# A change to a kernel

A Trainium2 kernel in raw Bass. Each change is traced through the code before it is run; then its result is given, and at the end why.

## The inputs

From the reference program:

~~~python
kernel_name = 'mk_seq_preln_d2_jaxref_r8_1499e8'
~~~

The reference program's inputs, by name, type and shape:

~~~text
L0_attn_hidden_states: float32 [4, 1024, 128]
L0_attn_wq: float32 [128, 128]
L0_attn_bq: float32 [128]
L0_attn_wk: float32 [128, 128]
L0_attn_bk: float32 [128]
L0_attn_wv: float32 [128, 128]
L0_attn_bv: float32 [128]
L0_attn_wo: float32 [128, 128]
L0_attn_bo: float32 [128]
L0_attn_wfq: float32 [128, 128]
L0_attn_bfq: float32 [128]
L0_attn_wfg: float32 [128, 128]
L0_attn_bfg: float32 [128]
L0_attn_up: float32 [16, 1, 8]
L0_attn_uz: float32 [16, 1, 8]
L0_ffn_gate_w: float32 [64, 128]
L0_ffn_gate_b: float32 [64]
L0_ffn_w1: float32 [64, 88, 128]
L0_ffn_w2: float32 [64, 128, 88]
L0_ffn_w3: float32 [64, 88, 128]
L0_ffn_ws1: float32 [176, 128]
L0_ffn_ws2: float32 [128, 176]
L0_ffn_ws3: float32 [176, 128]
L1_attn_ln1_g: float32 [128]
L1_attn_ln1_b: float32 [128]
L1_attn_wq: float32 [128, 128]
L1_attn_wk: float32 [128, 128]
L1_attn_wv: float32 [128, 128]
L1_attn_wo: float32 [128, 128]
L1_attn_bo: float32 [128]
L1_attn_ln2_g: float32 [128]
L1_attn_ln2_b: float32 [128]
L1_attn_w_ff1: float32 [128, 512]
L1_attn_b_ff1: float32 [512]
L1_attn_w_ff2: float32 [512, 128]
L1_attn_b_ff2: float32 [128]
L1_attn_w_d: float32 [128, 128]
L1_attn_b_d: float32 [128]
L1_ffn_router_w: float32 [8, 128]
L1_ffn_gate_w: float32 [8, 128, 256]
L1_ffn_gate_b: float32 [8, 256]
L1_ffn_up_w: float32 [8, 128, 256]
L1_ffn_up_b: float32 [8, 256]
L1_ffn_down_w: float32 [8, 256, 128]
L1_ffn_down_b: float32 [8, 128]
~~~

## The kernel

This version passes the check below. Parts that the changes do not touch are left out, as marked.

~~~python
from contextlib import ExitStack
import concourse.bass as bass
from concourse import mybir
F32 = mybir.dt.float32
F32R = mybir.dt.float32r
BF16 = mybir.dt.bfloat16
I32 = mybir.dt.int32
U32 = mybir.dt.uint32
ALU = mybir.AluOpType
ACT = mybir.ActivationFunctionType
X_AXIS = mybir.AxisListType.X
P = 128
D = 128
B, S = 4, 1024
NT = B * S // P
TB = S // P
# ... lines 17 to 21 left out
START = 1
# ... lines 23 to 25 left out
    def __init__(self, eng, sem, base=0, alone=False):
        self.eng, self.sem, self.base, self.alone, self.n = eng, sem, base, alone, 0
# ... lines 28 to 37 left out
def project_batches(nc, t, sem, ps):
    ctx = ExitStack()
    with ctx:
        def sb(name, shape, dt=F32):
            return ctx.enter_context(nc.sbuf_tensor(name, shape, dt))
# ... lines 43 to 48 left out
        stats = sb("stats", [P, TB, 6])
        mv = sb("mv", [P, TB, 2])
# ... lines 51 to 64 left out
        loaded, st_own, own, rst, trd, turned, xts, act, pe = (sem("p1_" + n) for n in (
# ... lines 66 to 121 left out
        def _(dve):
# ... lines 123 to 132 left out
            def normalise(b):
                dve.wait_ge(rst, b + 1)
                for i in range(TB):
                    last = dve.tensor_scalar(xn[:, i, :], X[:, b * TB + i, :], mv[:, i, 0:1],
                                             rstd[:, i:i + 1], ALU.subtract, ALU.mult)
                last.then_inc(trd, 1)
# ... lines 139 to 280 left out
def attend(nc, t, sem, ps):
    ctx = ExitStack()
    with ctx:
        def sb(name, shape, dt=F32):
            return ctx.enter_context(nc.sbuf_tensor(name, shape, dt))
        STEPS = 16
# ... lines 287 to 311 left out
        FIRST = sorted(halves(0, "Q", 0) + halves(0, "K", 0) + maxima(0.1, 0) + halves(8.2, "Q", 1, 1)
# ... lines 313 to 326 left out
        NF, NE = len(FIRST), len(batch_events(False))
# ... lines 328 to 381 left out
        def _(e):
            def turned(b, kind, u, c):
                return START + (b * NG + u) * 4 + (2 if kind == "K" else 0) + c + 1
            def event(b, ev, n):
# ... lines 386 to 407 left out
                else:
# ... lines 409 to 412 left out
                    src = {"Q": qrow, "K": krow, "M": mrow}[kind]
# ... lines 414 to 418 left out
            def score_step(b, n):
                g, hf, kt, pair = n // 32, n // 16 % 2, n // 2 % 8, n % 2
# ... lines 421 to 428 left out
            def values_step(b, k):
                g, hf, kt = k // STEPS, k // 8 % 2, k % 8
# ... lines 431 to 549 left out
E0, K0, CAP, I0 = 64, 6, 64, 88
SI = 2 * I0
# ... lines 552 to 559 left out
def normalise_chunk(dve, out, src, mv, c):
    for k in range(CH):
        tile = c * CH + k
        last = dve.tensor_scalar(out[:, k, :], src[:, tile, :], mv[:, 0, bass.ds(tile, 1)],
                                 mv[:, 1, bass.ds(tile, 1)], ALU.subtract, ALU.mult)
    return last
def finish_stats(dve, s, stats, mv, tmp, n):
# ... lines 567 to 569 left out
    s.done(dve.tensor_scalar(mv[:, 0, :], mv[:, 0, :], 0.5, None, ALU.mult))
# ... lines 571 to 573 left out
    s.do(dve.tensor_tensor(mv[:, 1, :], tmp[:, 0, :], tmp[:, 1, :], ALU.add))
STATS_STEPS = 7
def output_projection(nc, t, sem, ps):
    ctx = ExitStack()
    with ctx:
        def sb(name, shape, dt=F32):
            return ctx.enter_context(nc.sbuf_tensor(name, shape, dt))
        wo, bo = sb("wo0", [P, D]), sb("bo0", [P, D])
        ctile = sb("ctile", [P, 2, CH, D])
        cT = sb("ctxTt", [P, 2, CH * P])
        stats, tmp = sb("stats3", [P, NT, 6]), sb("tmp3", [P, 2, NT])
        X, att, mv = t["X"], t["att"], t["mv"]
        loaded, biased, taken, turned, turned_sb, proj, added, own, varr = (sem("p3_" + n) for n in (
            "loaded", "x_biased", "ctx_taken", "turned", "turned_copied", "projected", "added",
            "dve_steps", "var_ready"))
        block = ctx.enter_context(nc.Block())
        @block.sync
        def _(sp):
            for counter in (turned, added):
# ... lines 593 to 598 stand in the diff
            with pool.Fori(0, NC) as c:
                pool.tensor_tensor(X[:, bass.ds(c * CH, CH), :], X[:, bass.ds(c * CH, CH), :],
                                   bo[:].unsqueeze(1).broadcast_to([P, CH, D]), ALU.add).then_inc(biased, 1)
            pool.wait_ge(own, STATS_STEPS)
            pool.tensor_tensor(mv[:, 1, :], mv[:, 1, :], t["neg_half"][:, 0:NT], ALU.pow).then_inc(varr, 1)
            pool.wait_ge(varr, 1)
        @block.scalar
        def _(a):
            def take(c, i):
                a.activation(ctile[:, i, :, :], att[:, bass.ds(c * CH, CH), :], ACT.Copy).then_inc(taken, 1)
            def body(c, i, first, last):
# ... lines 610 to 613 left out
                a.activation(cT[:, i, :], ps[i][:], ACT.Copy).then_inc(turned_sb, 1)
# ... lines 615 to 617 left out
        def _(e):
            e.wait_ge(loaded, 32)
# ... lines 620 to 624 left out
            def body(c, i, first, last_chunk):
                if not last_chunk:
                    turn(c + 1, 1 - i)
                e.wait_ge(turned_sb, c + 1)
                if not first:
                    e.wait_ge(added, START + c - 1)
                for k in range(CH):
                    last = e.matmul(ps[2 + i][:, k * D:(k + 1) * D], cT[:, i, k * P:(k + 1) * P], wo[:],
# ... lines 633 to 637 left out
        def _(dve):
            def statistics(c):
                for k in range(CH):
                    dve.bn_stats(stats[:, c * CH + k, :], X[:, c * CH + k, :]).then_inc(t["stat_sem"], 1)
            def body(c, i, first, last):
                dve.wait_ge(proj, c + 1)
                dve.wait_ge(biased, c + 1)
                xc = X[:, bass.ds(c * CH, CH), :]
                dve.tensor_tensor(xc, xc, ps[2 + i][:].rearrange("p (k d) -> p k d", k=CH),
                                  ALU.add).then_inc(added, 1)
                if not first:
                    dve.wait_ge(added, START + c)
                    statistics(c - 1)
            chunks(dve, body)
            dve.wait_ge(added, START + NC)
# ... lines 653 to 667 stand in the diff
        sc = sb("gsc", [P, CH, E0])
        sel, rep, mask = sb("sel", [P, CH, E0]), sb("rep", [P, CH, E0]), sb("mask", [P, CH, E0])
        top = sb("top", [P, CH, 8])
        keyrow = sb("keyrow", [P, CH, E0])
        zero = sb("gzero", [P, E0])
# ... lines 673 to 680 stand in the diff
        rows = t["rows"].rearrange("(c k p) r -> c p k r", k=CH, p=P)
        DVE_STEPS = 9 + 3 * CH
        FIRST = 1
        @block.sync
# ... lines 685 to 694 stand in the diff
                    sp.wait_ge(own, FIRST + (c + 1) * DVE_STEPS)
                    sp.dma_start(rows[c], xrow[:, i, :, :]).then_inc(stored, 16)
            sp.wait_ge(stored, START + 16 * NC)
        @block.scalar
        def _(a):
            def exponentials(c, i):
                a.wait_ge(own, FIRST + c * DVE_STEPS + 2)
                a.activation(xrow[:, i, :, D:D + E0], sc[:], ACT.Exp).then_inc(ex, 1)
            def body(c, i, first, last):
                a.wait_ge(up, c + 1)
                a.wait_ge(hrd, START + c)
                a.activation(silu[:], t["bank23"][0:I0, :], ACT.Silu).then_inc(sil, 1)
                if not last:
                    exponentials(c + 1, 1 - i)
            exponentials(0, 0)
# ... lines 710 to 716 stand in the diff
                    last = e.transpose(ps[0][:, k * P:(k + 1) * P], xrow[:, i, k, 0:D], t["ident"][:])
                last.then_inc(turned, 1)
            def gate(c, i, first=False):
                e.wait_ge(turned_sb, c + 1)
                if not first:
                    e.wait_ge(own, FIRST + (c - 1) * DVE_STEPS + 2)
                    stand_alone(e)
                for k in range(CH):
                    last = e.matmul(ps[1][:, k * E0:(k + 1) * E0], xnT[:, i, k * P:(k + 1) * P], gw[:],
                                    start=True, stop=True)
                last.then_inc(gat, 1)
            def turn_keys(c):
                e.wait_ge(own, FIRST + (c + 1) * DVE_STEPS)
                e.wait_ge(t["keys_in"], START + c)
                stand_alone(e)
                for k in range(CH):
                    last = e.transpose(ps[7][0:E0, k * P:(k + 1) * P], keyrow[:, k, :], t["ident"][:])
                last.then_inc(kt, 1)
            def down_rows(c, i):
                e.wait_ge(hrd, START + c + 1)
                e.wait_ge(ysum, START + c)
# ... lines 738 to 742 left out
                last.then_inc(down, 1)
            def body(c, i, first, last_chunk):
                e.wait_ge(turned_sb, c + 1)
                e.wait_ge(hrd, START + c)
# ... lines 747 to 750 left out
                last.then_inc(up, 1)
# ... lines 752 to 765 left out
        def _(dve):
# ... lines 767 to 769 left out
            def normalise(c, i):
                normalise_chunk(dve, xrow[:, i, :, 0:D], X, mv, c).then_inc(norm, 1)
            def turned_rows(c, i):
                dve.wait_ge(turned, c + 1)
                dve.tensor_copy(xnT[:, i, :], ps[0][:]).then_inc(turned_sb, 1)
            def logits(c, i):
                s = Steps(dve, own, FIRST + c * DVE_STEPS, alone=True)
                dve.wait_ge(gat, c + 1)
# ... lines 778 to 780 left out
            def picks(c, i, first):
                s = Steps(dve, own, FIRST + c * DVE_STEPS + 2, alone=True)
                score = xrow[:, i, :, D:D + E0]
                dve.wait_ge(ex, c + 1)
# ... lines 785 to 800 left out
                if not first:
                    dve.wait_ge(kt, START + c)
                s.do(dve.tensor_tensor(keyrow[:], mask[:], bc(tokv[:, bass.ds(c * CH, CH)]), ALU.mult))
                assert s.n == DVE_STEPS - 2
            def hidden(c, i):
                dve.wait_ge(sil, c + 1)
                dve.tensor_tensor(hid[:, i, :], silu[:], t["bank45"][0:I0, :], ALU.mult).then_inc(hrd, 1)
            def finish(c):
                dve.wait_ge(kt, START + c + 1)
                dve.tensor_copy(keys[:, bass.ds(c * CH * P, CH * P)], ps[7][0:E0, :])\
                    .then_inc(t["keys_in"], 1)
                dve.wait_ge(down, c + 1)
                xc = X[:, bass.ds(c * CH, CH), :]
                dve.tensor_tensor(xc, xc, ps[6][:].rearrange("p (k d) -> p k d", k=CH),
                                  ALU.add).then_inc(ysum, 1)
            def body(c, i, first, last):
                if not last:
                    if not first:
                        dve.wait_ge(stored, START + 16 * c)
                    normalise(c + 1, 1 - i)
# ... lines 821 to 823 left out
                hidden(c, i)
                if not last:
                    logits(c + 1, 1 - i)
                if not first:
                    finish(c - 1)
# ... lines 829 to 835 stand in the diff
            dve.wait_ge(t["keys_in"], START + NC)
def pick_slots(nc, t, sem, ps):
    ctx = ExitStack()
    with ctx:
        def sb(name, shape, dt=F32):
            return ctx.enter_context(nc.sbuf_tensor(name, shape, dt))
# ... lines 842 to 844 left out
        first = sb("firstk", [P, CAP])
        both = sb("bothk", [E0, 2 * CAP])
        both2 = sb("bothk2", [E0, 2 * CAP])
        found = sb("found", [E0, CAP])
        keys, slotv = t["keys"], t["slotv"]
        own, turned = sem("p5_dve_steps"), sem("p5_turned")
        block = ctx.enter_context(nc.Block())
        @block.vector
        def _(dve):
            s = Steps(dve, own)
            s.done(dve.tensor_copy(fold[0:E0, :], keys[:, 0:half]))
            s.do(dve.tensor_copy(fold[E0:P, :], keys[:, half:N_TOK]))
# ... lines 857 to 874 left out
        def _(e):
            e.wait_ge(own, t["pick_steps"] - 5)
            e.transpose(ps[0][0:CAP, 0:E0], found[:], t["ident"][0:E0, 0:E0]).then_inc(turned, 1)
def routed_experts(nc, t, sem, ps):
    ctx = ExitStack()
    with ctx:
        def sb(name, shape, dt=F32):
            return ctx.enter_context(nc.sbuf_tensor(name, shape, dt))
        GT = 4
        NGR = E0 // 2 // GT
# ... lines 885 to 896 left out
        dst = sb("dstf", [P, NGR * GT])
        w13, wd = ([sem(f"p6_{n}_weights_{i}") for i in range(2)] for n in ("up", "down"))
        (ixr, dxr, gth, turned, turned_sb, up, sil, hrd, down, own, sct, freed, yrd) = (
            sem("p6_" + n) for n in (
                "index_ready", "target_ready", "gathered", "turned", "turned_copied", "up_done",
                "silu_done", "hidden_ready", "down_done", "dve_steps", "scattered", "scatter_over",
                "y_ready"))
# ... lines 904 to 915 left out
        def _(sp):
            for counter in (up, down, yrd, hrd, freed):
                sp.sem_inc(counter, START)
            def body(g, i, before, last, pair):
                if before >= 2:
                    sp.wait_ge(up, START + g - 1)
                sp.dma_start(w1[:, i, :], t["w1T"][:, bass.ds(g * EG * I0, EG * I0)]).then_inc(w13[i], 16)
                sp.dma_start(w3[:, i, :], t["w3T"][:, bass.ds(g * EG * I0, EG * I0)]).then_inc(w13[i], 16)
# ... lines 924 to 1009 left out
        def _(dve):
# ... lines 1011 to 1031 left out
            def turned_rows(g):
                dve.wait_ge(turned, g + 1)
                dve.tensor_copy(xT[:], ps[0][:]).then_inc(turned_sb, 1)
            def results(g, i):
                dve.wait_ge(freed, START + g)
                dve.wait_ge(down, START + g + 1)
# ... lines 1038 to 1040 left out
            def body(g, i, before, last, pair):
                dve.wait_ge(sil, g + 1)
                dve.tensor_tensor(hid[:, i, :], silu[:], ps[2][0:I0, :], ALU.mult).then_inc(hrd, 1)
# ... lines 1044 to 1054 left out
FF = 4 * D
E1, F1 = 8, 256
KSCALE = DH1 ** -0.25
def rstd_of(pool, t, own, steps, ready):
    pool.wait_ge(own, steps)
    pool.tensor_tensor(t["mv"][:, 1, :], t["mv"][:, 1, :], t["neg_half"][:, 0:NT], ALU.pow).then_inc(ready, 1)
def expert_weights(nc, t, sb, sem):
    NF = F1 // P
# ... lines 1063 to 1066 left out
    w["loaded"], w["split_high"], w["split"] = (sem("w7_" + n) for n in ("loaded", "high_parts", "low_parts"))
    def load(sp):
        for dst, n in (("gate7", "gate_w1"), ("up7", "up_w1")):
            sp.dma_start(w[dst][:], t[n].rearrange("e d f -> d e f")).then_inc(w["loaded"], 16)
        sp.dma_start(w["down7"][:].rearrange("p e n d -> p (e n) d"),
                     t["down_w1"].rearrange("e (n p) d -> p (e n) d", p=P)).then_inc(w["loaded"], 16)
    def split(pool):
        pool.wait_ge(w["loaded"], 48)
# ... lines 1075 to 1083 left out
def combine(nc, t, sem, ps):
    ctx = ExitStack()
    with ctx:
        def sb(name, shape, dt=F32):
            return ctx.enter_context(nc.sbuf_tensor(name, shape, dt))
        YB = 4
        yk = sb("yk", [P, YB, CH, K0 * D])
        ysum = sb("ysumt", [P, 2, CH, D])
        stats, tmp = sb("stats7", [P, NT, 6]), sb("tmp7", [P, 2, NT])
        X, XO, mv = t["X"], t["XO"], t["mv"]
        ld = [sem(f"p7_rows_loaded_{i}") for i in range(YB)]
        summed, added, stat, own, var1, nrm = (sem("p7_" + n) for n in (
            "summed", "added", "stats", "dve_steps", "rstd_ready", "normed"))
# ... lines 1097 to 1099 left out
        def _(sp):
            sp.sem_inc(summed, START)
            def load(c, i):
                sp.dma_start(yk[:, i, :, :], y[c]).then_inc(ld[i], 16)
            for c in range(YB):
                load(c, c)
            with sp.Fori(1, NC // YB) as c4:
                for i in range(YB):
# ... lines 1108 to 1113 stand in the diff
            rstd_of(pool, t, own, STATS_STEPS, var1)
            rstd_of(pool, t, own, 2 * STATS_STEPS, var1)
            pool.wait_ge(var1, 2)
        @block.vector
        def _(dve):
            def statistics(src, c, done):
                for k in range(CH):
                    dve.bn_stats(stats[:, c * CH + k, :], src[:, c * CH + k, :]).then_inc(done, 1)
            def add(c, i, count, first=False):
                dve.wait_ge(ld[i], count)
                for k in range(CH):
                    last = dve.reduce_sum(ysum[:, i % 2, k, :], yk[:, i, k, :].rearrange("p (s d) -> p d s", s=K0),
                                          X_AXIS)
                last.then_inc(summed, 1)
                if not first:
                    dve.wait_ge(added, c)
                    statistics(X, c - 1, stat)
                dve.wait_ge(summed, START + c + 1)
                xc = X[:, bass.ds(c * CH, CH), :]
                dve.tensor_tensor(xc, xc, ysum[:, i % 2, :, :], ALU.add).then_inc(added, 1)
# ... lines 1134 to 1138 left out
            dve.wait_ge(added, NC)
            statistics(X, NC - 1, stat)
            dve.wait_ge(stat, NT)
            finish_stats(dve, Steps(dve, own), stats, mv, tmp, NT)
            dve.wait_ge(var1, 1)
            def normalise(c):
                normalise_chunk(dve, XO[:, bass.ds(c * CH, CH), :], X, mv, c).then_inc(nrm, 1)
            normalise(0)
            with dve.Fori(1, NC) as c:
                normalise(c)
                dve.wait_ge(nrm, c)
                statistics(XO, c - 1, stat)
            dve.wait_ge(nrm, NC)
# ... lines 1152 to 1157 stand in the diff
        def sb(name, shape, dt=F32):
            return ctx.enter_context(nc.sbuf_tensor(name, shape, dt))
# ... lines 1160 to 1168 stand in the diff
        ktok, vtok = sb("ktok", [P, TB, D]), sb("vtok", [P, NT, D])
        qs, qe, qn = sb("qs", [P, CH, D]), sb("qe", [P, CH, D]), sb("qn", [P, CH, D])
        qT = sb("q1T", [P, N_TOK])
        qm, qd = sb("qm", [P, CH * H1]), sb("qd", [P, CH * H1])
        km, ksum, krec = sb("km", [P, 2]), sb("ksum", [P, 1]), sb("krec", [P, 1])
        cmat = sb("cmat", [P, D])
# ... lines 1175 to 1182 stand in the diff
            "projected"))
        h_copied, k_copied, v_copied, q_exp, q_copied, k_exp, e_copied, a_copied = (
            sem("p8_" + n) for n in ("h_copied", "k_copied", "v_copied", "q_exp_done", "q_copied",
                                     "k_exp_done", "exp_k_copied", "a_copied"))
        block = ctx.enter_context(nc.Block())
        Q_STEPS, K_STEPS = 5, 4
        def batches(eng, body):
            body(0, True, False)
            with eng.Fori(1, B - 1) as b:
                body(b, False, False)
            body(B - 1, False, True)
        @block.sync
# ... lines 1195 to 1207 stand in the diff
            pool.wait_ge(ld, LOADED)
            with pool.Fori(0, B) as b:
                pool.wait_ge(nrm, (b + 1) * CB)
                xc = XO[:, bass.ds(b * TB, TB), :]
                pool.tensor_tensor(xc, xc, bo[:].unsqueeze(1).broadcast_to([P, TB, D]), ALU.add)\
                    .then_inc(biased, 1)
            rstd_of(pool, t, own2, STATS_STEPS, rst)
            pool.wait_ge(rst, 1)
        @block.tensor
        def _(e):
            e.wait_ge(ld, LOADED)
            def turn(c, i):
                e.wait_ge(nrm, c + 1)
# ... lines 1221 to 1223 left out
            def project(c, i):
                e.wait_ge(h_copied, c + 1)
                e.wait_ge(k_copied, START + c)
                e.matmul(ps[1][:], wk[:], hT[:, i, :], start=True, stop=True).then_inc(kmm, 1)
# ... lines 1228 to 1232 left out
            def turn_q(c):
                e.wait_ge(q_own, (c + 1) * Q_STEPS)
# ... lines 1235 to 1239 left out
            def turn_k(b):
                e.wait_ge(k_exp, b + 1)
                e.wait_ge(added, START + b * CB)
# ... lines 1243 to 1253 left out
            def apply(b):
                e.wait_ge(k_own, (b + 1) * K_STEPS)
# ... lines 1256 to 1289 left out
        def _(a):
            a.wait_ge(ld, LOADED)
            def copy_h(c, i):
                a.wait_ge(turned, c + 1)
                a.activation(hT[:, i, :], ps[0][:], ACT.Identity, bias=lncol[:, 1:2],
                             scale=lncol[:, 0:1]).then_inc(h_copied, 1)
# ... lines 1296 to 1343 left out
        def _(dve):
            dve.wait_ge(ld, LOADED)
            def normalise(c, i):
                normalise_chunk(dve, h[:, i, :, :], XO, mv, c).then_inc(nrm, 1)
# ... lines 1348 to 1383 left out
            def add(b):
                dve.wait_ge(projected, b + 1)
                dve.wait_ge(biased, b + 1)
                for c in range(CB):
                    xc = XO[:, bass.ds(b * TB + c * CH, CH), :]
                    dve.tensor_tensor(xc, xc, ps[6 + c][:].rearrange("p (k d) -> p k d", k=CH),
                                      ALU.add).then_inc(added, 1)
                dve.wait_ge(added, START + (b + 1) * CB)
                for k in range(TB):
                    dve.bn_stats(stats[:, b * TB + k, :], XO[:, b * TB + k, :]).then_inc(stat, 1)
            def body(b, first, last):
# ... lines 1395 to 1397 left out
                if not last:
                    dve.wait_ge(turned, b * CB + 1)
                    normalise(b * CB + 2, 0)
# ... lines 1401 to 1404 left out
                if not last:
                    dve.wait_ge(turned, b * CB + 2)
                    normalise(b * CB + 3, 1)
# ... lines 1408 to 1410 left out
            normalise(0, 0)
            normalise(1, 1)
            batches(dve, body)
            maxima_k(B - 1)
            context(B - 1)
# ... lines 1416 to 1439 stand in the diff
        @block.sync
# ... lines 1441 to 1455 stand in the diff
            def rstd(c):
                v = mv[:, 1, bass.ds(c * CH, CH)]
                pool.wait_ge(own, (c + 1) * STATS_STEPS)
                pool.tensor_tensor(v, v, t["neg_half"][:, 0:CH], ALU.pow).then_inc(rst, 1)
            def body(c, i, first, last):
                cs = bass.ds(c * CH, CH)
                pool.wait_ge(ysum, START + c)
                pool.tensor_tensor(yb[:, i, :, :], XO[:, cs, :],
                                   bf2[:].unsqueeze(1).broadcast_to([P, CH, D]), ALU.add).then_inc(yb_r, 1)
                pool.tensor_tensor(X[:, cs, :], X[:, cs, :],
                                   bd[:].unsqueeze(1).broadcast_to([P, CH, D]), ALU.add).then_inc(xb_r, 1)
# ... lines 1467 to 1471 left out
            pool.wait_ge(rst, NC)
        @block.tensor
        def _(e):
            e.wait_ge(ld, LOADED)
            def turn(c, i):
                e.wait_ge(nrm, c + 1)
# ... lines 1478 to 1480 left out
            def back(c, i, between=None):
                e.wait_ge(gl, START + (c + 1) * NF)
                e.wait_ge(ysum, START + c)
# ... lines 1484 to 1487 left out
                last.then_inc(f2, 1)
                if between:
                    between()
                e.wait_ge(ysum, START + c + 1)
                e.wait_ge(yts, START + c)
                for k in range(CH):
                    last = e.transpose(ps[6][:, k * P:(k + 1) * P], y[:, k, :], t["ident"][:])
                last.then_inc(yturned, 1)
                e.wait_ge(yts, START + c + 1)
                e.wait_ge(xs, START + c)
# ... lines 1498 to 1500 left out
                last.then_inc(d1, 1)
            def body(c, i, first, last):
                e.wait_ge(hts, c + 1)
                for n in range(NF):
                    if not first:
                        e.wait_ge(gl, START + (c - 1) * NF + n + 1)
                    e.matmul(ps[1 + n][:], wf1[:, n * P:(n + 1) * P], hT[:, i, :], start=True,
                             stop=True).then_inc(f1, 1)
# ... lines 1509 to 1518 left out
        def _(a):
            a.wait_ge(ld, LOADED)
            def turned_rows(c, i):
                a.wait_ge(turned, START + c + 1)
                a.activation(hT[:, i, :], ps[0][:], ACT.Identity, bias=lncol[:, 1:2],
                             scale=lncol[:, 0:1]).then_inc(hts, 1)
            def turned_sums(c):
                a.wait_ge(yturned, START + c + 1)
                a.activation(yT[:], ps[6][:], ACT.Copy).then_inc(yts, 1)
            def body(c, i, first, last):
                if not first:
                    a.wait_ge(f2, START + c - 1)
                for n in range(NF):
                    a.wait_ge(f1, c * NF + n + 1)
                    a.activation(f[:, i, n, :], ps[1 + n][:], ACT.Gelu_apprx_tanh,
                                 bias=bf1[:, n:n + 1]).then_inc(gl, 1)
                if not last:
                    turned_rows(c + 1, 1 - i)
                if not first:
                    turned_sums(c - 1)
                if last:
                    turned_sums(c)
            turned_rows(0, 0)
# ... lines 1542 to 1549 stand in the diff
                dve.wait_ge(yb_r, c + 1)
                dve.wait_ge(yturned, START + c)
                dve.tensor_tensor(y[:], ps[5][:].rearrange("p (k d) -> p k d", k=CH), yb[:, i, :, :],
                                  ALU.add).then_inc(ysum, 1)
                dve.wait_ge(d1, c + 1)
                dve.wait_ge(xb_r, c + 1)
                xc = X[:, bass.ds(c * CH, CH), :]
                dve.tensor_tensor(xc, xc, ps[7][:].rearrange("p (k d) -> p k d", k=CH),
                                  ALU.add).then_inc(xs, 1)
                dve.wait_ge(xs, START + c + 1)
                for k in range(CH):
                    dve.bn_stats(stats[:, c * CH + k, :], X[:, c * CH + k, :]).then_inc(stat, 1)
                dve.wait_ge(stat, (c + 1) * CH)
                cs = bass.ds(c * CH, CH)
                finish_stats(dve, Steps(dve, own, c * STATS_STEPS, alone=True), stats[:, cs, :],
# ... lines 1565 to 1577 stand in the diff
        def sb(name, shape, dt=F32):
            return ctx.enter_context(nc.sbuf_tensor(name, shape, dt))
        NF = F1 // P
# ... lines 1581 to 1589 stand in the diff
        prob, mx, pw = sb("prob7", [P, CH, E1]), sb("mx7", [P, CH]), sb("pw7", [P, 2, CH, E1])
        pT = sb("pT7", [E1, CH * P])
        sil = sb("sil7", [P, 2, CH * P])
# ... lines 1593 to 1601 stand in the diff
        DVE_STEPS = 12 + 2 * CH
        UN = E1 * NF
        ADDS = E1 * CH
        out = t["out"].rearrange("b (n k p) d -> (b n) p k d", k=CH, p=P)
        @block.sync
# ... lines 1607 to 1623 stand in the diff
            def turn(c, i):
                e.wait_ge(nrm, c + 1)
                e.wait_ge(ini, START + c)
                for k in range(CH):
                    last = e.transpose(ps[0][:, k * P:(k + 1) * P], xf[:, k, :], t["ident"][:])
                last.then_inc(turned, 1)
            def router(c, i):
                e.wait_ge(xts, 2 * c + 1)
                for k in range(CH):
                    last = e.matmul(ps[1][:, k * E1:(k + 1) * E1], xT[:, k * P:(k + 1) * P], rw[:],
                                    start=True, stop=True)
                last.then_inc(rt, 1)
            def turn_weights(c, i):
                e.wait_ge(own, (c + 1) * DVE_STEPS)
                stand_alone(e)
                for k in range(CH):
                    last = e.transpose(ps[6][0:E1, k * P:(k + 1) * P], pw[:, i, k, :], t["ident"][:])
                last.then_inc(pt, 1)
            def bias(c, i):
                e.wait_ge(ptr, c + 1)
                e.wait_ge(xts, 2 * c + 2)
# ... lines 1645 to 1647 left out
                last.then_inc(db, 1)
            def down(c, x):
                e.wait_ge(hd, START + c * UN + (x + 1) * NF)
                e.wait_ge(ac, START + c * ADDS + x * CH)
# ... lines 1652 to 1655 left out
                last.then_inc(dn, 1)
            def body(c, i, first, last_chunk):
                for x in range(E1):
                    for n in range(NF):
                        u = x * NF + n
                        if u == 0:
                            e.wait_ge(xls, c + 1)
                        e.wait_ge(hd, START + c * UN + max(u - 1, 0))
# ... lines 1664 to 1668 left out
                        m.then_inc(gu, 1)
# ... lines 1670 to 1692 left out
        def _(a):
            a.wait_ge(ld, LOADED)
            def turned_rows(c, i):
                a.wait_ge(turned, START + c + 1)
                a.wait_ge(rt, START + c)
                a.activation(xT[:], ps[0][:], ACT.Copy).then_inc(xts, 1)
                a.activation(xh[:, i, :], ps[0][:], ACT.Copy).then_inc(xts, 1)
            def exponentials(c):
                a.wait_ge(own, c * DVE_STEPS + 2)
                a.activation(prob[:], sc[:], ACT.Exp).then_inc(ex, 1)
            def body(c, i, first, last_chunk):
                for u in range(UN):
                    a.wait_ge(gu, c * UN + u + 1)
                    a.wait_ge(hd, START + c * UN + max(u - 1, 0))
                    a.activation(sil[:, u % 2, :], ps[2 + 2 * (u % 2)][:], ACT.Silu,
                                 bias=bg[:, u // NF, u % NF:u % NF + 1]).then_inc(sl, 1)
# ... lines 1709 to 1717 left out
        @block.vector
        def _(dve):
            dve.wait_ge(ld, LOADED)
            def bc(ap):
                return ap.unsqueeze(2).broadcast_to([P, CH, E1])
            def route(c, i, u, first=False):
# ... lines 1724 to 1730 stand in the diff
                    dve.tensor_tensor(xl[:, i, :], xT[:], xh[:, i, :].bitcast(F32), ALU.subtract)\
                        .then_inc(xls, 1)
                elif u == 6:
                    dve.wait_ge(rt, START + c + 1)
                    lg = ps[1][:, 0:CH * E1].rearrange("p (k e) -> p k e", k=CH)
                    s.do(dve.reduce_max(mx[:], lg, X_AXIS))
                    s.do(dve.tensor_tensor(sc[:], lg, bc(mx[:]), ALU.subtract))
                elif u == 9:
                    dve.wait_ge(ex, c + 1)
# ... lines 1740 to 1759 left out
                elif u == 14:
                    dve.wait_ge(pt, c + 1)
                    dve.tensor_copy(pT[:], ps[6][0:E1, :]).then_inc(ptr, 1)
                elif u == 15:
                    dve.wait_ge(db, c + 1)
                    if not first:
                        dve.wait_ge(st, START + 16 * (c - 1))
                    dve.tensor_tensor(acc[:, i, :, :], X[:, bass.ds(c * CH, CH), :],
                                      ps[0][:].rearrange("p (k d) -> p k d", k=CH),
                                      ALU.add).then_inc(ini, 1)
            def add_expert(c, i, x):
                dve.wait_ge(dn, c * E1 + x + 1)
                for k in range(CH):
                    if x:
                        dve.wait_ge(ac, START + c * ADDS + (x - 1) * CH + k + 1)
                    else:
                        dve.wait_ge(ini, START + c + 1)
                    dve.scalar_tensor_tensor(out=acc[:, i, k, :], in0=ps[7][:, k * D:(k + 1) * D],
                                             scalar=pw[:, i, k, x:x + 1], in1=acc[:, i, k, :],
                                             op0=ALU.mult, op1=ALU.add).then_inc(ac, 1)
            def body(c, i, first, last_chunk):
                for x in range(E1):
                    for n in range(NF):
                        u = x * NF + n
                        dve.wait_ge(sl, c * UN + u + 1)
                        dve.scalar_tensor_tensor(out=hid[:, x % 2, n, :], in0=ps[3 + 2 * (u % 2)][:],
                                                 scalar=bu[:, x, n:n + 1], in1=sil[:, u % 2, :],
                                                 op0=ALU.add, op1=ALU.mult).then_inc(hd, 1)
# ... lines 1788 to 1801 left out
def network(nc, t):
    with ExitStack() as ctx:
        def sb(name, shape, dt=F32, c=ctx):
            return c.enter_context(nc.sbuf_tensor(name, shape, dt))
        def sem(name):
            return ctx.enter_context(nc.semaphore(name))
# ... lines 1808 to 1814 left out
        t["X"] = sb("X", [P, NT, D])
        t["mv"] = sb("mv_all", [P, 2, NT])
        t["neg_half"] = sb("neg_half", [P, NT])
# ... lines 1818 to 1820 left out
        with nc.Block() as block:
            @block.sync
            def _(sp):
                sp.dma_start(ident[:], t["ident"]).then_inc(consts, 16)
                sp.wait_ge(consts, 16)
            @block.gpsimd
# ... lines 1827 to 1832 stand in the diff
            with ExitStack() as c2:
                t["gco"] = sb("gco", [P, NT, 2, H0], F32, c2)
                attention_buffers(t, lambda n, shape, dt=F32: sb(n, shape, dt, c2), sem)
                project_batches(nc, t, sem, ps)
                attend(nc, t, sem, ps)
            output_projection(nc, t, sem, ps)
        with ExitStack() as c:
            for n, dt in (("slotv", F32), ("tok", F32), ("full", F32), ("gidx", I32)):
                t[n] = sb(n, [P, E0 // 2], dt, c)
            with ExitStack() as c2:
                t["keys"] = sb("keys", [E0, N_TOK], F32, c2)
                gate_and_shared(nc, t, sem, ps)
                pick_slots(nc, t, sem, ps)
# ... lines 1846 to 1851 stand in the diff
        experts_of_two(nc, t, sem, ps)
def constants(np):
    u = np.arange(S, dtype=np.float64) - S // 2
    u2_low = np.mod(u * u, 128)
    one = np.ones(S)
    krows = np.stack([u * u - u2_low, u2_low, u * u - u2_low, u2_low, u, u, -one, -one], -1)
    part = np.arange(P)
    return {
# ... lines 1860 to 1862 left out
        "block32": (part[:, None] // DH1 == part[None] // DH1).astype(np.float32),
        "tokv": (N_TOK - P * np.arange(NT)[None] - part[:, None]).astype(np.float32),
    }
def kernel(**inputs):
# ... lines 1867 to 1869 left out
    a = {k: np.asarray(v) for k, v in inputs.items()}
    l0, f0, l1, f1 = ({k[len(p):]: v for k, v in a.items() if k.startswith(p)}
# ... lines 1872 to 1901 left out
~~~

## The check

Each version is built for the chip and then run in the instruction-level simulator with its race detector on. The run must end, and the outputs must be finite and agree with the reference within bounds. A version can fail by a data race, a semaphore race, a deadlock, NaN or inf, wrong values, a read of memory that it has not written, or a refusal by the build. The simulator fills memory that was never written with NaN and refuses most reads of bytes that still belong to an earlier tile.

## Change 1, to the kernel above

~~~diff
--- before.py
+++ after.py
@@ -593,6 +593,7 @@
                 sp.sem_inc(counter, START)
             sp.dma_start(wo[:], t["wo"]).then_inc(loaded, 16)
             sp.dma_start(bo[:], t["bo"].partition_broadcast(P)).then_inc(loaded, 16)
+            load_weights(sp, t["w4"])
         @block.gpsimd
         def _(pool):
             pool.wait_ge(loaded, 32)
@@ -653,15 +654,25 @@
             statistics(NC - 1)
             dve.wait_ge(t["stat_sem"], NT)
             finish_stats(dve, Steps(dve, own), stats, mv, tmp, NT)
+def load_weights(sp, w):
+    for dst, src in w["transfers"]:
+        sp.dma_start(dst, src).then_inc(w["loaded"], 16)
+def gate_weights(t, sb, sem):
+    shapes = {"gw": [P, E0], "gb": [P, E0], "ws1": [P, SI], "ws3": [P, SI], "ws2": [I0, 2, D], "tokv": [P, NT]}
+    w = {n: sb(n, shape) for n, shape in shapes.items()}
+    w["loaded"] = sem("p4_loaded")
+    w["transfers"] = [(w["gw"][:], t["gate_wT"]), (w["ws1"][:], t["ws1T"]), (w["ws3"][:], t["ws3T"]),
+                      (w["ws2"][:], t["ws2T"]), (w["tokv"][:], t["tokv"]),
+                      (w["gb"][:], t["gate_b0"].partition_broadcast(P))]
+    return w
 def gate_and_shared(nc, t, sem, ps):
     ctx = ExitStack()
     with ctx:
         def sb(name, shape, dt=F32):
             return ctx.enter_context(nc.sbuf_tensor(name, shape, dt))
-        gw, gb = sb("gw", [P, E0]), sb("gb", [P, E0])
-        ws1, ws3 = sb("ws1", [P, SI]), sb("ws3", [P, SI])
-        ws2 = sb("ws2", [I0, 2, D])
-        tokv = sb("tokv", [P, NT])
+        gw, gb, ws1, ws3, ws2, tokv, loaded = (t["w4"][n] for n in ("gw", "gb", "ws1", "ws3", "ws2", "tokv",
+                                                                    "loaded"))
+        LOADED = 16 * len(t["w4"]["transfers"])
         xrow = sb("xrow", [P, 2, CH, ROW])
         xnT = sb("xnT", [P, 2, CH * P])
         mx, den = sb("gmx", [P, 2, CH]), sb("gden", [P, 2, CH])
@@ -673,8 +684,8 @@
         silu = sb("silu", [I0, 2 * CH * P])
         hid = sb("hid", [I0, 2, 2 * CH * P])
         X, mv, keys = t["X"], t["mv"], t["keys"]
-        (loaded, norm, turned, turned_sb, up, sil, hrd, down, gat, ex, own, kt, stored, ysum) = (
-            sem("p4_" + n) for n in ("loaded", "x_normed", "turned", "turned_copied", "up_done", "silu_done",
+        (norm, turned, turned_sb, up, sil, hrd, down, gat, ex, own, kt, stored, ysum) = (
+            sem("p4_" + n) for n in ("x_normed", "turned", "turned_copied", "up_done", "silu_done",
                                      "hidden_ready", "down_done", "gate_done", "exp_done", "dve_steps",
                                      "keys_turned", "rows_stored", "z_added"))
         block = ctx.enter_context(nc.Block())
@@ -685,10 +696,6 @@
         def _(sp):
             for counter in (stored, hrd, ysum, kt, t["keys_in"]):
                 sp.sem_inc(counter, START)
-            for dst, src in ((gw[:], "gate_wT"), (ws1[:], "ws1T"), (ws3[:], "ws3T"), (ws2[:], "ws2T"),
-                             (tokv[:], "tokv")):
-                sp.dma_start(dst, t[src]).then_inc(loaded, 16)
-            sp.dma_start(gb[:], t["gate_b0"].partition_broadcast(P)).then_inc(loaded, 16)
             with sp.Fori(0, NC // 2) as c2:
                 for i in range(2):
                     c = 2 * c2 + i
@@ -710,7 +717,7 @@
             chunks(a, body)
         @block.tensor
         def _(e):
-            e.wait_ge(loaded, 16 * 6)
+            e.wait_ge(loaded, LOADED)
             def turn(c, i):
                 e.wait_ge(norm, c + 1)
                 for k in range(CH):
@@ -829,7 +836,7 @@
                 if last:
                     finish(c)
             normalise(0, 0)
-            dve.wait_ge(loaded, 16 * 6)
+            dve.wait_ge(loaded, LOADED)
             turned_rows(0, 0)
             logits(0, 0)
             chunks(dve, body)
@@ -1108,6 +1115,7 @@
                     c = YB * c4 + i
                     sp.wait_ge(summed, START + c - YB + 1)
                     load(c, i)
+            load_weights(sp, t["w8"])
             t["w7"]["load"](sp)
         @block.gpsimd
         def _(pool):
@@ -1152,6 +1160,16 @@
             statistics(XO, NC - 1, stat)
             dve.wait_ge(stat, 2 * NT)
             finish_stats(dve, Steps(dve, own, STATS_STEPS), stats, mv, tmp, NT)
+def linear_weights(t, sb, sem):
+    shapes = {"wk": [P, D], "wqv": [P, 2 * D], "wo": [P, D], "bo": [P, D], "block32": [P, D], "ln": [P, 2]}
+    w = {n: sb("l1_" + n, shape) for n, shape in shapes.items()}
+    w["loaded"] = sem("p8_loaded")
+    col = lambda v: v.rearrange("(p a) -> p a", a=1)
+    w["transfers"] = [(w["wk"][:], t["l1_wk"]), (w["wqv"][:, 0:D], t["l1_wq"]),
+                      (w["wqv"][:, D:2 * D], t["l1_wv"]), (w["wo"][:], t["l1_wo"]),
+                      (w["block32"][:], t["block32"]), (w["bo"][:], t["l1_bo"].partition_broadcast(P)),
+                      (w["ln"][:, 0:1], col(t["ln1_g"])), (w["ln"][:, 1:2], col(t["ln1_b"]))]
+    return w
 def linear_attention(nc, t, sem, ps):
     ctx = ExitStack()
     with ctx:
@@ -1160,9 +1178,9 @@
         CB = TB // CH
         assert CB == 2
         W = CH * P
-        wk, wqv, wo, bo = sb("wk1", [P, D]), sb("wqv1", [P, 2 * D]), sb("wo1", [P, D]), sb("bo1", [P, D])
-        lncol = sb("ln1col", [P, 2])
-        block32 = sb("block32", [P, D])
+        wk, wqv, wo, bo, lncol, block32, ld = (t["w8"][n] for n in ("wk", "wqv", "wo", "bo", "ln", "block32",
+                                                                    "loaded"))
+        LOADED = 16 * len(t["w8"]["transfers"])
         h = sb("h1", [P, 2, CH, D])
         hT = sb("h1T", [P, 2, W])
         kT, ke = sb("k1T", [P, N_TOK]), sb("k1e", [P, S])
@@ -1175,8 +1193,8 @@
         aT = sb("a1T", [P, S])
         stats, tmp = sb("stats8", [P, NT, 6]), sb("tmp8", [P, 2, NT])
         XO, mv = t["XO"], t["mv"]
-        ld, nrm, biased, stat, rst, own2, q_own, k_own, added = (sem("p8_" + n) for n in (
-            "loaded", "normed", "xo_biased", "stats", "rstd_ready", "stat_steps", "q_steps", "k_steps",
+        nrm, biased, stat, rst, own2, q_own, k_own, added = (sem("p8_" + n) for n in (
+            "normed", "xo_biased", "stats", "rstd_ready", "stat_steps", "q_steps", "k_steps",
             "added"))
         turned, kmm, qvm, q_turned, e_turned, ctx_done, applied, projected = (sem("p8_" + n) for n in (
             "turned", "k_done", "qv_done", "q_turned", "exp_k_turned", "context_done", "applied",
@@ -1195,13 +1213,7 @@
         def _(sp):
             for counter in (k_copied, v_copied, q_copied, added):
                 sp.sem_inc(counter, START)
-            for dst, n in ((wk[:], "l1_wk"), (wqv[:, 0:D], "l1_wq"), (wqv[:, D:2 * D], "l1_wv"),
-                           (wo[:], "l1_wo"), (block32[:], "block32")):
-                sp.dma_start(dst, t[n]).then_inc(ld, 16)
-            sp.dma_start(bo[:], t["l1_bo"].partition_broadcast(P)).then_inc(ld, 16)
-            for i, n in enumerate(("ln1_g", "ln1_b")):
-                sp.dma_start(lncol[:, i:i + 1], t[n].rearrange("(p a) -> p a", a=1)).then_inc(ld, 16)
-        LOADED = 16 * 8
+            load_weights(sp, t["w9"])
         @block.gpsimd
         def _(pool):
             t["w7"]["do_split"](pool)
@@ -1416,24 +1428,37 @@
             add(B - 1)
             dve.wait_ge(stat, NT)
             finish_stats(dve, Steps(dve, own2), stats, mv, tmp, NT)
+def feed_forward_weights(t, sb, sem):
+    NF = FF // P
+    shapes = {"wf1": [P, FF], "wf2": [P, NF, D], "wd": [P, D], "ln": [P, 2], "bf1": [P, NF], "bf2": [P, D],
+              "bd": [P, D]}
+    w = {n: sb("ff_" + n, shape) for n, shape in shapes.items()}
+    w["loaded"] = sem("p9_loaded")
+    col = lambda v: v.rearrange("(p a) -> p a", a=1)
+    w["transfers"] = [(w["wf1"][:], t["w_ff1"]), (w["wd"][:], t["w_d"]),
+                      (w["wf2"][:], t["w_ff2"].rearrange("(f p) d -> p f d", p=P)), (w["bf1"][:], t["b_ff1"]),
+                      (w["bf2"][:], t["b_ff2"].partition_broadcast(P)),
+                      (w["bd"][:], t["b_d"].partition_broadcast(P)),
+                      (w["ln"][:, 0:1], col(t["ln2_g"])), (w["ln"][:, 1:2], col(t["ln2_b"]))]
+    return w
 def feed_forward(nc, t, sem, ps):
     ctx = ExitStack()
     with ctx:
         def sb(name, shape, dt=F32):
             return ctx.enter_context(nc.sbuf_tensor(name, shape, dt))
         NF = FF // P
-        wf1, wf2, wd = sb("wf1", [P, FF]), sb("wf2", [P, NF, D]), sb("wd", [P, D])
-        lncol, bf1 = sb("ln2col", [P, 2]), sb("bf1", [P, NF])
-        bf2, bd = sb("bf2", [P, D]), sb("bd", [P, D])
+        wf1, wf2, wd, lncol, bf1, bf2, bd, ld = (t["w9"][n] for n in ("wf1", "wf2", "wd", "ln", "bf1", "bf2",
+                                                                      "bd", "loaded"))
+        LOADED = 16 * len(t["w9"]["transfers"])
         h, hT = sb("h2", [P, 2, CH, D]), sb("h2T", [P, 2, CH * P])
         f = sb("f2", [P, 2, NF, CH * P])
         y, yT = sb("y2", [P, CH, D]), sb("y2T", [P, CH * P])
         yb = sb("yb2", [P, 2, CH, D])
         stats, tmp = sb("stats9", [P, NT, 6]), sb("tmp9", [P, 2, CH])
         X, XO, mv = t["X"], t["XO"], t["mv"]
-        ld, nrm, turned, hts, f1, gl, f2, ysum, yturned, yts, d1, xs, stat, own, rst, yb_r, xb_r = (
+        nrm, turned, hts, f1, gl, f2, ysum, yturned, yts, d1, xs, stat, own, rst, yb_r, xb_r = (
             sem("p9_" + n) for n in (
-                "loaded", "normed", "turned", "turned_copied", "ff1_done", "gelu_done", "ff2_done",
+                "normed", "turned", "turned_copied", "ff1_done", "gelu_done", "ff2_done",
                 "y_summed", "y_turned", "y_copied", "wd_done", "x_added", "stats", "dve_steps",
                 "rstd_ready", "y_biased", "x_biased"))
         block = ctx.enter_context(nc.Block())
@@ -1441,15 +1466,7 @@
         def _(sp):
             for counter in (ysum, yts, xs, gl, f2, turned, yturned):
                 sp.sem_inc(counter, START)
-            for dst, n in ((wf1[:], "w_ff1"), (wd[:], "w_d")):
-                sp.dma_start(dst, t[n]).then_inc(ld, 16)
-            sp.dma_start(wf2[:], t["w_ff2"].rearrange("(f p) d -> p f d", p=P)).then_inc(ld, 16)
-            sp.dma_start(bf1[:], t["b_ff1"]).then_inc(ld, 16)
-            sp.dma_start(bf2[:], t["b_ff2"].partition_broadcast(P)).then_inc(ld, 16)
-            sp.dma_start(bd[:], t["b_d"].partition_broadcast(P)).then_inc(ld, 16)
-            for i, n in enumerate(("ln2_g", "ln2_b")):
-                sp.dma_start(lncol[:, i:i + 1], t[n].rearrange("(p a) -> p a", a=1)).then_inc(ld, 16)
-        LOADED = 16 * 8
+            load_weights(sp, t["w10"])
         @block.gpsimd
         def _(pool):
             pool.wait_ge(ld, LOADED)
@@ -1542,8 +1559,9 @@
             chunks(a, body)
         @block.vector
         def _(dve):
-            def normalise(c, i):
-                dve.wait_ge(turned, START + c - 1)
+            def normalise(c, i, fresh=False):
+                if not fresh:
+                    dve.wait_ge(turned, START + c - 1)
                 normalise_chunk(dve, h[:, i, :, :], XO, mv, c).then_inc(nrm, 1)
             def back(c, i):
                 dve.wait_ge(f2, START + c + 1)
@@ -1565,13 +1583,21 @@
                              mv[:, :, cs], tmp, CH)
             def body(c, i, first, last):
                 if not last:
-                    normalise(c + 1, 1 - i)
+                    normalise(c + 1, 1 - i, fresh=first)
                 if not first:
                     back(c - 1, 1 - i)
                 if last:
                     back(c, i)
-            normalise_chunk(dve, h[:, 0, :, :], XO, mv, 0).then_inc(nrm, 1)
+            normalise(0, 0, fresh=True)
             chunks(dve, body)
+def router_weights(t, sb, sem):
+    NF = F1 // P
+    shapes = {"rw": [P, E1], "bg": [P, E1, NF], "bu": [P, E1, NF], "bdn": [E1, D]}
+    w = {n: sb("moe_" + n, shape) for n, shape in shapes.items()}
+    w["loaded"] = sem("p10_loaded")
+    w["transfers"] = [(w["rw"][:], t["router_wT"]), (w["bdn"][:], t["down_b1"])]\
+        + [(w[n][:].rearrange("p e n -> p (e n)"), t[src]) for n, src in (("bg", "gate_b1"), ("bu", "up_b1"))]
+    return w
 def experts_of_two(nc, t, sem, ps):
     ctx = ExitStack()
     with ctx:
@@ -1581,9 +1607,8 @@
         w = t["w7"]
         wdn = w["down7"]
         gate, upw = ([w[n + "_high"], w[n + "_low"]] for n in ("gate7", "up7"))
-        rw = sb("rw", [P, E1])
-        bg, bu = sb("bg7", [P, E1, NF]), sb("bu7", [P, E1, NF])
-        bdn = sb("bdn7", [E1, D])
+        rw, bg, bu, bdn, ld = (t["w10"][n] for n in ("rw", "bg", "bu", "bdn", "loaded"))
+        LOADED = 16 * len(t["w10"]["transfers"])
         xf, xT = sb("xf7", [P, CH, D]), sb("xf7T", [P, CH * P])
         xh, xl = sb("xf7h", [P, 2, CH * P], F32R), sb("xf7l", [P, 2, CH * P], F32R)
         sc, rep, top = sb("sc7", [P, CH, E1]), sb("rep7", [P, CH, E1]), sb("top7", [P, CH, 8])
@@ -1593,9 +1618,9 @@
         hid = sb("hid7", [P, 2, NF, CH * P])
         acc = sb("acc7", [P, 2, CH, D])
         X, mv = t["X"], t["mv"]
-        ld, nrm, turned, xts, xls, own, ex, rt, pt, ptr, db, ini, gu, sl, hd, dn, ac, st = (
+        nrm, turned, xts, xls, own, ex, rt, pt, ptr, db, ini, gu, sl, hd, dn, ac, st = (
             sem("p10_" + n) for n in (
-                "loaded", "normed", "turned", "turned_copied", "low_ready", "dve_steps", "exp_done", "routed",
+                "normed", "turned", "turned_copied", "low_ready", "dve_steps", "exp_done", "routed",
                 "p_turned", "p_copied", "bias_done", "acc_begun", "gate_up_done", "silu_done",
                 "hidden_ready", "down_done", "accumulated", "stored"))
         block = ctx.enter_context(nc.Block())
@@ -1607,17 +1632,12 @@
         def _(sp):
             for counter in (hd, turned, st, ac, ini, rt):
                 sp.sem_inc(counter, START)
-            sp.dma_start(rw[:], t["router_wT"]).then_inc(ld, 16)
-            for dst, n in ((bg, "gate_b1"), (bu, "up_b1")):
-                sp.dma_start(dst[:].rearrange("p e n -> p (e n)"), t[n]).then_inc(ld, 16)
-            sp.dma_start(bdn[:], t["down_b1"]).then_inc(ld, 16)
             with sp.Fori(0, NC // 2) as c2:
                 for i in range(2):
                     c = 2 * c2 + i
                     sp.wait_ge(ac, START + (c + 1) * ADDS)
                     sp.dma_start(out[c], acc[:, i, :, :]).then_inc(st, 16)
             sp.wait_ge(st, START + 16 * NC)
-        LOADED = 16 * 4
         @block.tensor
         def _(e):
             e.wait_ge(ld, LOADED)
@@ -1724,7 +1744,8 @@
                 at = {1: 0, 4: 0, 6: 0, 9: 2, 10: 5, 11: 5 + CH, 12: 7 + CH, 13: 8 + 2 * CH}
                 s = Steps(dve, own, c * DVE_STEPS + at.get(u, 0), alone=True)
                 if u == 1:
-                    dve.wait_ge(turned, START + c)
+                    if not first:
+                        dve.wait_ge(turned, START + c)
                     normalise_chunk(dve, xf, X, mv, c).then_inc(nrm, 1)
                 elif u == 4:
                     dve.wait_ge(xts, 2 * c + 2)
@@ -1827,6 +1848,7 @@
             def _(pool):
                 pool.memset(t["neg_half"][:], -0.5)
         t["ident"] = ident
+        t["w4"] = gate_weights(t, sb, sem)
         with ExitStack() as c:
             t["qkv"] = sb("qkv", [P, NT, 3 * D], F32, c)
             t["att"] = t["qkv"][:, :, 0:D]
@@ -1846,6 +1868,8 @@
             routed_experts(nc, t, sem, ps)
         t["XO"] = sb("XO", [P, NT, D])
         t["w7"] = expert_weights(nc, t, sb, sem)
+        t["w8"], t["w9"], t["w10"] = (weights(t, sb, sem) for weights in (
+            linear_weights, feed_forward_weights, router_weights))
         combine(nc, t, sem, ps)
         linear_attention(nc, t, sem, ps)
         feed_forward(nc, t, sem, ps)
~~~

### Trace

1. The diff in order.
   - `output_projection`: SP also issues `load_weights(sp, t["w4"])`, after the `wo0` and `bo0` loads.
   - `gate_weights`: new; buffers gw, gb, ws1, ws3, ws2, tokv, semaphore `p4_loaded`, six transfers.
   - `gate_and_shared`: takes those from `t["w4"]`. Its SP loads go, and PE and DVE wait for `LOADED`.
   - `combine`: SP issues the `w8` transfers before `w7` load.
   - `linear_weights` and `linear_attention`: same pattern with `p8_loaded`; SP there issues `w9`.
   - `feed_forward_weights` and `feed_forward`: same with `p9_loaded`; SP issues `w10`. DVE drops the `turned` wait for chunks 0 and 1.
   - `router_weights` and `experts_of_two`: same with `p10_loaded`; `route` u=1 drops the `turned` wait if `first`.
   - `network`: `w4` is allocated after `ident`, and w8 to w10 after `w7`.

2. Transfer counts. w4: gw, ws1, ws3, ws2, tokv, gb = 6, giving 96, the old `16 * 6`. w8: wk, two halves of wqv, wo, block32, bo, two ln columns = 8, giving 128. w9: wf1, wd, wf2, bf1, bf2, bd, two ln columns = 8, giving 128. w10: rw, bdn, bg, bu = 4, giving 64. Each wait asks for the full total, so the Trainium skill's page on DMA (only the full increment means that all data landed) is satisfied even with shared semaphores.

3. Unpacking. Semaphore lists after removing "loaded": gate has 13 variables and 13 names; linear 8 and 8; feed-forward 16 and 16; experts 17 and 17. The tile tuples draw by key: "ln" goes to `lncol`, "bdn" to `bdn`. Shapes equal the old ones: ws2 [I0, 2, D], bdn [E1, D], wf2 [P, NF, D] with NF = 512/128 = 4. `LOADED` is now set before the blocks that close over it.

4. Tile names. Could `l1_wk` or `l1_wo` collide with DRAM names? The DRAM declarations are left out. The passing code had SBUF tiles named `block32` and `tokv` beside inputs with those keys, and the new names do not repeat a printed SBUF name. Nothing printed makes a clash.

5. Does a prefetched buffer overlap another live one? w4 is entered in the network's own context before the phase stacks, so no later phase can take its bytes. w8 to w10 are entered after the `with ExitStack() as c` body has closed and stay to the end. Their first writes are in `combine`, `linear_attention` and `feed_forward`, after the routed-expert blocks. No other writer is printed.

6. Readers. Gate: PE waits 96 before its matmuls, and DVE waits 96 before `turned_rows(0, 0)`; the earlier `normalise(0, 0)` reads only X and mv. Linear: Pool, PE, ACT and DVE all wait `LOADED`. Feed-forward: Pool, PE and ACT wait; the printed DVE code reads no weights. Experts: PE, ACT and DVE wait. In `output_projection` the waits for 32 are on `p3_loaded`, which the new transfers do not touch.

7. A hidden role of the old loads: SP made its `sem_inc(counter, START)` before issuing them, so an engine past `ld` knew that START was in. Now `ld` can be full before the block begins. Each START counter has to be ordered again without it.

8. Gate (SP order: stored, hrd, ysum, kt, keys_in). PE in body 0 waits `hrd` >= 1; DVE's first `hrd` increment needs `sil` >= 1, from ACT, which itself waits `up` and `hrd` >= 1. Only START can meet these. `ysum` >= 1 in `down_rows(0)`: DVE adds only after `down` >= 1, later. `keys_in` >= 1 in `turn_keys(0)`: DVE adds to it only after `kt` >= 2. SP incremented `kt` before `keys_in`, so PE's first `kt` increment follows START; DVE's first wait of 2 means START plus keys of chunk 0. `stored` is raised by SP and by SP's own later DMAs. Closed.

9. Linear. `k_copied` >= 1 in `project(0)` precedes the kmm increment; the ACT line that raises `k_copied` is left out, as are the v and q uses. `added` >= 1 in `turn_k(0)`: DVE raises `added` only after `projected` >= 1, which comes at the end of that batch's chain. DVE's later wait for START + 2 = 3 needs both of its own and START. Printed uses close.

10. Feed-forward (ysum, yts, xs, gl, f2, turned, yturned). With the old DVE code, chunk 1 waits `turned` >= START + 0 = 1. Could PE's `turn(0)` meet that before SP? Yes, since PE needs only `nrm` >= 1 and a full `ld`. That would be a semaphore race. The diff removes exactly this wait: `body` passes `fresh=first`, so chunk 1 has none. It needs none, as h[:, 1] has had no reader in this block.

11. Chunk 2 writes h[:, 0] and waits `turned` >= 2. Could PE's turns 0 and 1 give 2 without START? PE's body 0 starts with `e.wait_ge(hts, 1)`; ACT raises `hts` after `turned` >= START + 1 = 2, when only START and turn 0 exist. Where turn(1) stands in body is left out, but it overwrites ps[0], which the `hts` wait protects. So START and turn 0 make the 2. A middle trip, c = 4, waits for 4: START and turns 0 to 2, the last reader of h[:, 0] being turn 2. Chunk 7 waits 7, turns 0 to 5, where turn 5 read h[:, 1]. Correct.

12. The rest of that block. ACT, past `turned` >= 2, has START on gl and f2, as SP raised those earlier. PE's `gl` >= 5 in `back(0)` therefore carries them on. `yturned` is raised after `turned`: DVE waits it >= 1 before raising `ysum`, and PE's first `yturned` needs `ysum` >= 2, so only START meets the 1. Pool's `ysum` >= 1 comes before `yb_r`, which DVE's increment needs. PE's `yts` >= 1 and `xs` >= 1 come before the yturned and d1 that their increments need. Closed.

13. Experts (hd, turned, st, ac, ini, rt). PE's `turn(0)` waits `ini` >= 1; DVE raises `ini` only at u=15, so this is START, and START on turned is in. ACT waits `turned` >= 2 and `rt` >= 1; PE's `router(0)` needs `xts` from ACT, so that 1 is START too. DVE's `rt` >= 2 at u=6 then carries all six. Dropping the `turned` wait for chunk 0 is harmless: xf is unread. The calls of `route` are left out; even if chunk 1 were also `first`, DVE has by then waited rt of chunk 0, which comes after turn 0.

14. Space. w4 holds 256 + 256 + 704 + 704 + 1024 + 128 = 3072 bytes throughout. w8 is 3080, w9 5656, w10 672. In `combine`, yk takes 48 KiB and X with XO 32 KiB. In `linear_attention` the printed tiles are roughly 75 KiB beside X, XO, the expert weights and these. That stays below 208 KiB as far as printed. The attention and routed-expert totals, each growing by 3 KiB, cannot be formed.

15. Weighing. The riskiest new access is the feed-forward `turned` counter without the `ld` ordering; `normalise(c + 1, 1 - i, fresh=first)` with ACT's `turned` >= START + 1 closes it. The early weight DMAs are closed by the full-count waits. What remains is unseen: START waits in the left-out linear lines, and space in the early phases. The forecast is that it passes.

Verdict before the run: it passes the check (chance of passing: 83 in 100).

### Result

The version passed the check.

## Why change 1 passed

A near version failed with a semaphore race:

~~~text
SemaphoreRace: PE (I-11950) increments semaphore 212:p9_turned from 1 to 2 and is not ordered after DVE (I-12261)'s wait for it >= 1, which can be met by SP (I-11860) (incremented it to 1) and also by this update: on hardware the wait may pass after either.
~~~

From that version to this one:

~~~diff
--- before.py
+++ after.py
@@ -1560,6 +1560,7 @@
         @block.vector
         def _(dve):
-            def normalise(c, i):
-                dve.wait_ge(turned, START + c - 1)
+            def normalise(c, i, fresh=False):
+                if not fresh:
+                    dve.wait_ge(turned, START + c - 1)
                 normalise_chunk(dve, h[:, i, :, :], XO, mv, c).then_inc(nrm, 1)
             def back(c, i):
@@ -1583,10 +1584,10 @@
             def body(c, i, first, last):
                 if not last:
-                    normalise(c + 1, 1 - i)
+                    normalise(c + 1, 1 - i, fresh=first)
                 if not first:
                     back(c - 1, 1 - i)
                 if last:
                     back(c, i)
-            normalise_chunk(dve, h[:, 0, :, :], XO, mv, 0).then_inc(nrm, 1)
+            normalise(0, 0, fresh=True)
             chunks(dve, body)
 def router_weights(t, sb, sem):
@@ -1744,5 +1745,6 @@
                 s = Steps(dve, own, c * DVE_STEPS + at.get(u, 0), alone=True)
                 if u == 1:
-                    dve.wait_ge(turned, START + c)
+                    if not first:
+                        dve.wait_ge(turned, START + c)
                     normalise_chunk(dve, xf, X, mv, c).then_inc(nrm, 1)
                 elif u == 4:
~~~

The easiest break was the ordering that the weight loads used to give. In `feed_forward` SP runs its `sp.sem_inc(counter, START)` loop first and formerly issued the loads after it, so any engine past `ld` knew that START was in. Now `load_weights(sp, t["w9"])` runs in `linear_attention`, and `ld` can be full before that loop.

The near version kept `dve.wait_ge(turned, START + c - 1)` for chunk 1, a wait for 1. PE's `turn(0)` needs only `nrm` >= 1 from chunk 0, so its increment is ordered neither after that wait nor after SP. The message names this: PE takes `p9_turned` from 1 to 2, while DVE's wait for >= 1 can be met by SP or by PE. The rule comes from the message.

The passing version calls `normalise(c + 1, 1 - i, fresh=first)`, so chunk 1 has no wait. It needs none: `h[:, 1]` has had no reader in the block. Chunk 2 waits for 2, and ACT's `a.wait_ge(turned, START + c + 1)` before `hts` holds PE's later increments back, provided the unprinted call of `turn(1)` follows PE's `hts` wait.

In the passing kernel before the change, `ld` could fill only after SP's increments, which protected the same wait.

The trace in hindsight. The forecast was right. Step 10 decided it: it derived the near version's race from `turn(0)` needing only `nrm` >= 1 and a full `ld`, and named the removed wait. Step 11 checked three of the waits that remain, 2, 4 and 7 for chunks 2, 4 and 7. Step 1's statement that DVE drops the `turned` wait for chunks 0 and 1 is false: chunk 0 had none, since the old code called `normalise_chunk` directly; only the wait of chunk 1 went. Nothing later rests on it, and step 10 says it rightly. Step 11 rested on the left-out place of `turn(1)`, step 9 on left-out ACT lines, step 13 on left-out calls of `route`, and step 14 left two space totals open. The pass settles those for the build and the simulator; it settles nothing about the chip.

To carry over. When loads move to an earlier block, check each first wait on a counter that is pre-incremented by START: their completion semaphore no longer orders engines after that increment. A first-trip wait that guards no reader can then be met by START or by another engine's increment.
